# A change to a kernel

A Trainium2 kernel in raw Bass. Each change is traced through the code before it is run; then its result is given, and at the end why.

## The inputs

From the reference program:

~~~python
kernel_name = 'mk_xattn_ffn_d2_seqx_r4_d4caa7'
~~~

The reference program's inputs, by name, type and shape:

~~~text
x: float32 [32, 112, 256]
ctx_1024: float32 [32, 375, 256]
L0_xattn_Wk: float32 [256, 256]
L0_xattn_Wv: float32 [256, 256]
L0_xattn_bv: float32 [256]
L0_xattn_Wq: float32 [256, 256]
L0_xattn_bq: float32 [256]
L0_xattn_Wo: float32 [256, 256]
L0_xattn_bo: float32 [256]
L0_ffn_gate_kernel: float32 [256, 16]
L0_ffn_gate_bias: float32 [16]
L0_ffn_w_gate: float32 [16, 256, 128]
L0_ffn_w_up: float32 [16, 256, 128]
L0_ffn_w_down: float32 [16, 128, 256]
L0_ffn_sw_gate: float32 [256, 256]
L0_ffn_sw_up: float32 [256, 256]
L0_ffn_sw_down: float32 [256, 256]
L1_xattn_Wq: float32 [256, 256]
L1_xattn_bq: float32 [256]
L1_xattn_Wk: float32 [256, 256]
L1_xattn_bk: float32 [256]
L1_xattn_Wv: float32 [256, 256]
L1_xattn_bv: float32 [256]
L1_xattn_Wo: float32 [256, 256]
L1_xattn_bo: float32 [256]
L1_ffn_ew: float32 [6, 3]
L1_ffn_act_w: float32 [6]
L1_ffn_We: float32 [20, 256, 256]
L1_ffn_be: float32 [20, 256]
L1_ffn_Wq: float32 [6, 256, 256]
L1_ffn_Wk: float32 [6, 256, 256]
L1_ffn_Wv: float32 [6, 256, 256]
L1_ffn_Wo: float32 [6, 256, 256]
L1_ffn_ln_g: float32 [256]
L1_ffn_ln_b: float32 [256]
~~~

## The kernel

This version passes the check below. Parts that the changes do not touch are left out, as marked.

~~~python
from contextlib import ExitStack
import concourse.bass as bass
import numpy as np
from concourse import mybir
ALU = mybir.AluOpType
ACT = mybir.ActivationFunctionType
AX = mybir.AxisListType.X
F32 = mybir.dt.float32
BF16 = mybir.dt.bfloat16
I32 = mybir.dt.int32
P = 128
B, S, D = 32, 112, 256
SC = 375
NT, CT = 3, 125
NB = 4
T = NB * S
G = B // NB
DC = D // P
E, M = 16, 128
NG, GE = 4, 4
XH, XD = 16, 16
NODES, PREV = 6, 5
FH, FD = 8, 32
STRIPS = 4
L0_EPS, DAG_EPS = 1e-5, 1e-6
MASKED = -1e30
DAG = []
_at = 0
for _c in range(NODES):
    _n = min(_c + 1, PREV)
    DAG.append(((_c - 1, _at + _n - 1), (_c - _n, _at), (_c - _n + _n // 2, _at + _n // 2)))
    _at += _n
# ... lines 33 to 38 stand in the diff
SETS, _n = [], 0
for _w in range(WINDOWS):
    SETS.append([(_n + i, *s) for i, s in enumerate(window_sets(_w))])
    _n += len(SETS[-1])
def lag(w):
# ... lines 44 to 59 stand in the diff
    with ExitStack() as ctx:
        def sb(name, shape, dt=F32):
            return ctx.enter_context(nc.sbuf_tensor(name, shape, dt))
        def sem(name):
            return ctx.enter_context(nc.semaphore(name))
        bank = [ctx.enter_context(nc.psum_tensor(f"bank{i}", [P, 512], F32)) for i in range(8)]
        x2_dram = nc.dram_tensor("x2_scratch", [B * S, D], F32, kind="Internal").ap()
        x_wq, x_wk, x_wv, x_wo = (sb(f"x_w{n}", [P, DC, D]) for n in "qkvo")
        f_edge = sb("f_edge", [P, NODES, DC, D])
        f_wq = sb("f_wq", [P, NODES, DC, D])
        f_kk = sb("f_kk", [P, NODES, DC, D])
        f_vv = sb("f_vv", [P, NODES, DC, D])
        f_wo = sb("f_wo", [P, NODES, DC, D])
        ident = sb("ident", [P, P])
        causal = sb("causal", [S, S])
# ... lines 75 to 78 left out
        bo1 = sb("bo1", [S, D])
        ln_g = sb("ln_g", [S, D])
        ln_b = sb("ln_b", [S, D])
        half_mask = sb("half_mask", [P, 2])
        bq0 = sb("bq0", [P, DC])
        raw_bq0, raw_bv0 = sb("raw_bq0", [P, DC]), sb("raw_bv0", [P, DC])
        bq1, bk1, bv1 = sb("bq1", [P, DC]), sb("bk1", [P, DC]), sb("bv1", [P, DC])
        bq1_half = sb("bq1_half", [P, 2, DC])
        ewc = sb("ewc", [P, NODES, 3])
        actw = sb("actw", [P, NODES])
        be_in = sb("be_in", [P, 3, NODES, DC])
        be_q = sb("be_q", [P, NODES, DC])
        be_kv = sb("be_kv", [P, 2, NODES, DC])
# ... lines 92 to 94 left out
        def cut(*shape):
            n = int(np.prod(shape))
            v = arena[:, at[0]:at[0] + n]
            at[0] += n
            assert at[0] <= ARENA, at[0]
            names = "abcd"[:len(shape)]
            if len(shape) == 1:
                return v
            return v.rearrange(f"p ({' '.join(names)}) -> p {' '.join(names)}", **dict(zip(names, shape)))
# ... lines 104 to 114 left out
        xg, xn, x1, xb = cut(NB, D), cut(NB, D), cut(NB, D), cut(NB, D)
# ... lines 116 to 134 left out
        yg, x3 = cut(NB, D), cut(NB, D)
        cT = cut(DC, T)
        node = [cut(DC, T) for _ in range(NODES + 1)]
        keys = cut(DC, NB, STRIPS, S)
        qhT = cut(2, DC, T)
        aT = cut(DC, T)
        vx = cut(2, NB, D)
        vv = cut(NB, D)
        SLOTS = 3
# ... lines 144 to 150 stand in the diff
        mv = sb("mv", [S, NB, 2])
        rs_v, rs_y, rs_t = sb("rs_v", [S, NB]), sb("rs_y", [S, NB]), sb("rs_t", [S, NB])
        RING = 8
        nmax, nbias = sb("nmax", [S, RING, NB]), sb("nbias", [S, RING, NB])
        rsum, rinv = sb("rsum", [S, RING, NB]), sb("rinv", [S, RING, NB])
        setup_loaded = sem("setup_loaded")
        fused = sem("fused")
        fused_copied = sem("fused_copied")
        loaded = sem("loaded")
        inputs_used = sem("inputs_used")
        vec = sem("vec")
        norm_ready = sem("norm_ready")
        turned = sem("turned")
        xnT_ready = sem("xnT_ready")
        q_ps, q_ready = sem("q_ps"), sem("q_ready")
# ... lines 166 to 168 left out
        o_ps, o_ready = sem("o_ps"), sem("o_ready")
        out_ps = sem("out_ps")
        bias_added = sem("bias_added")
        logit_ps, sig_ready = sem("logit_ps"), sem("sig_ready")
        comb_ready, combT_ps, combT_ready = sem("comb_ready"), sem("combT_ps"), sem("combT_ready")
        gu_ps, th_ready = sem("gu_ps"), sem("th_ready")
        h1_done, h2_done = sem("h1_done"), sem("h2_done")
        cb_ps, inter_ready, down_ps = sem("cb_ps"), sem("inter_ready"), sem("down_ps")
        k_ps, k_ready = sem("k_ps"), sem("k_ready")
        v_ps, v_ready = sem("v_ps"), sem("v_ready")
        e_ps, e_ready = sem("e_ps"), sem("e_ready")
        rinv_ready, normed = sem("rinv_ready"), sem("normed")
        x3_ready, node_ready = sem("x3_ready"), sem("node_ready")
# ... lines 182 to 187 stand in the diff
            q_ps, q_ready, s_ps, max_ready, exp_done, t_ps, t_copied, o_ps, o_ready, out_ps,
# ... lines 189 to 213 stand in the diff
                for s in per_iteration:
                    sp.sem_clear(s)
                for s in engines or (go_pe, go_act, go_dve, go_pool):
                    sp.sem_inc(s, 1)
            n = [0]
            def load(dst, src):
                n[0] += 16
                sp.dma_start(dst, src).then_inc(setup_loaded, 16)
# ... lines 222 to 283 left out
            with sp.Fori(0, G - 1) as g:
# ... lines 285 to 287 left out
                sp.wait_ge(loaded, LOADS)
                release()
            store_group(G - 1, x2_dram, xn)
            def load_group2(g):
                sp.dma_start(yg[0:S], x2_dram[bass.ds(g * T, T), :].rearrange("(b s) d -> s b d", s=S)).then_inc(loaded, 16)
                for c in range(DC):
                    sp.dma_start(cT[:, c].rearrange("p (b s) -> p b s", b=NB),
                                 a["ctxT"][c * P:(c + 1) * P, bass.ds(g * NB * SC, NB * SC)].rearrange(
                                     "p (b s) -> p b s", b=NB)[:, :, 0:S]).then_inc(loaded, 16)
            release(go_pool)
            sp.wait_ge(result, 1)
# ... lines 299 to 318 stand in the diff
            pe.wait_ge(setup_loaded, counts["setup"])
            jobs = [(wq0, wk0), (wv0, wo0)] + [(weT[:, i], wkv[:, i]) for i in range(2 * NODES)]
            for i, (lhsT, rhs) in enumerate(jobs):
# ... lines 322 to 346 left out
            def go():
                pe.wait_ge(go_pe, 1)
                pe.sem_clear(go_pe)
            def turn(k):
# ... lines 351 to 370 left out
            with pe.Fori(0, G):
# ... lines 372 to 407 left out
                for k in range(E + 3):
# ... lines 409 to 429 left out
                    if k >= 1:
                        pe.wait_ge(inter_ready, k)
                        for b in range(NB):
                            last = mm(bank[b // 2][0:S, (b % 2) * D:(b % 2 + 1) * D],
                                      inter[:, (k - 1) % 2, b * S:(b + 1) * S], w_down[:, k - 1, :],
                                      start=(k == 1 and b % 2 == 0), stop=(k == E + 2), skip_group_check=True)
                        last.then_inc(down_ps, 1)
            readouts = []
            def next_bank(s, n):
                if len(readouts) >= 3:
                    pe.wait_ge(*readouts[-3])
                readouts.append((s, n))
                return bank[PROJECTION_BANKS[(len(readouts) - 1) % 3]]
            def project_half(bk, w, xT, h, done):
                for o in range(DC):
                    for i in range(DC):
# ... lines 446 to 508 stand in the diff
                                                       node[NODES][:, i, h * TH + b * S:h * TH + (b + 1) * S], ident[:, :])
                    last.then_inc(fin_ps, 1)
            def scores(w, n, c, b, par):
                if n >= 3:
                    pe.wait_ge(exp_done, n - 2)
                last = mm(bank[n % 3][0:S, 0:T], qhT[:, par, c, b * S:(b + 1) * S],
                          keys[:, c, b].rearrange("p j s -> p (j s)"), start=True, stop=(w >= 2))
                if w < 2:
                    last = mm(bank[n % 3][0:S, 0:T], ident_h[0:S],
                              causal_h[0:S], start=False, stop=True)
                last.then_inc(s_ps, 1)
# ... lines 520 to 527 left out
            def weigh(w, n, c, b, par):
                pe.wait_ge(t_copied, n + 1)
                for j in range(STRIPS):
                    col = c * P + 32 * j
                    last = mm(bank[6][32 * j:32 * j + 32, c * TH + b % HB * S:c * TH + (b % HB + 1) * S],
# ... lines 533 to 570 stand in the diff
                act.wait_ge(go_act, 1)
                act.sem_clear(go_act)
            def take_turned(k, dst):
                act.wait_ge(turned, k + 1)
                for c in range(DC):
                    nc.scalar.activation(dst[:, c, :], bank[c][:, 0:T], ACT.Identity).then_inc(xnT_ready, 1)
            with act.Fori(0, G):
                go()
                take_turned(0, xnT)
                for o in range(DC):
                    act.wait_ge(q_ps, o + 1)
                    nc.scalar.activation(qT[:, o, :], bank[2 + o][:, 0:T], ACT.Identity,
                                         bias=bq0[:, o:o + 1]).then_inc(q_ready, 1)
                for b in range(NB):
                    act.wait_ge(max_ready, b + 1)
                    nc.scalar.activation(pr0[0:S, b, :], bank[4 + b][0:S, 0:SC], ACT.Exp, bias=nbias[:, 0, b:b + 1],
                                         scale=float(D) ** -0.5, accum_out=rsum[:, 0, b:b + 1]).then_inc(exp_done, 1)
                act.wait_ge(o_ps, NB)
                for c in range(DC):
                    nc.scalar.activation(oT[:, c, :], bank[2 + c][:, 0:T], ACT.Identity).then_inc(o_ready, 1)
                take_turned(1, xnT)
                act.wait_ge(logit_ps, 1)
                nc.scalar.activation(sig[0:S], bank[2][0:S, 0:NB * E].rearrange("p (b e) -> p b e", b=NB),
                                     ACT.Tanh, scale=0.5).then_inc(sig_ready, 1)
                for k in range(E + 2):
                    act.wait_ge(gu_ps, k + 1)
                    if k >= 2:
# ... lines 598 to 620 stand in the diff
                            n = SETS[w][i][0]
                            act.wait_ge(max_ready, n + 1)
                            if n >= SLOTS:
                                act.wait_ge(normed, n - SLOTS + 1)
                            for j in range(STRIPS):
                                last = nc.scalar.activation(
# ... lines 627 to 638 stand in the diff
            chain = [0]
            def link(ins):
                chain[0] += 1
                ins.then_inc(vec, 1)
                dve.wait_ge(vec, chain[0])
# ... lines 644 to 669 stand in the diff
                V.tensor_scalar(bq1_half[:, par, :], bq1[:], half_mask[:, par:par + 1], None, ALU.mult)
            V.tensor_tensor(be_q[:], be_in[:, 0], ewc[:, :, 0:1].to_broadcast([P, NODES, DC]), ALU.mult)
            dsts = [score0[:], value0[:]] + [f_kk[:, i] for i in range(NODES)] + [f_vv[:, i] for i in range(NODES)]
            for i, dst in enumerate(dsts):
                dve.wait_ge(fused, i + 1)
                V.tensor_copy(dst, bank[i % 8][:, :].rearrange("p (c n) -> p c n", c=DC)).then_inc(fused_copied, 1)
# ... lines 676 to 684 left out
            def route():
# ... lines 686 to 715 left out
                link(V.scalar_tensor_tensor(comb[0:S], rank[0:S], 3.5, s64, ALU.is_lt, ALU.mult))
                link(V.tensor_reduce(csum[0:S], comb[0:S], axis=AX, op=ALU.add))
                link(V.tensor_scalar(csum[0:S], csum[0:S], 1e-20, None, ALU.add))
                link(V.reciprocal(csum[0:S], csum[0:S]))
                V.scalar_tensor_tensor(comb[0:S], comb[0:S], 2.5, csum[0:S].unsqueeze(2).to_broadcast([S, NB, E]),
# ... lines 721 to 727 stand in the diff
                    V.tensor_scalar(nbias[:, 0, b:b + 1], nmax[:, 0, b:b + 1], -float(D) ** -0.5, None,
                                    ALU.mult).then_inc(max_ready, 1)
                for b in range(NB):
# ... lines 731 to 735 left out
                link(V.reciprocal(rinv[:, 0, :], rsum[:, 0, :]))
                dve.wait_ge(bias_added, 1)
                for b in range(NB):
                    dve.wait_ge(out_ps, b // 2 + 1)
                    last = V.scalar_tensor_tensor(x1[0:S, b, :], bank[b // 2][0:S, (b % 2) * D:(b % 2 + 1) * D],
# ... lines 741 to 747 stand in the diff
                    dve.wait_ge(th_ready, k + 1)
                    if k >= 2:
                        dve.wait_ge(inter_ready, k - 1)
                    V.scalar_tensor_tensor(h1[:, k % 2, :], th[:, k % 2, :], 1.0, bank[4 + k % 2][:, 0:T],
                                           ALU.add, ALU.mult).then_inc(h1_done, 1)
# ... lines 753 to 758 left out
                    else:
                        V.scalar_tensor_tensor(h2[:, k % 2, :], h1[:, k % 2, :], 0.5, bank[6 + k % 2][:, 0:T],
                                               ALU.mult, ALU.mult).then_inc(h2_done, 1)
                        dve.wait_ge(h2_done, k - 1)
                        dve.wait_ge(cb_ps, k - 1)
                        V.tensor_tensor(inter[:, k % 2, :], h2[:, k % 2, :], bank[2 + k % 2][:, 0:T], ALU.mult).then_inc(inter_ready, 1)
                    if k == 0:
                        dve.wait_ge(combT_ps, 1)
                        V.tensor_copy(combT[0:E, :], bank[3][0:E, 0:T]).then_inc(combT_ready, 1)
                dve.wait_ge(down_ps, E + 2)
# ... lines 769 to 854 stand in the diff
                            V.tensor_reduce(nbias[:, n % RING, :], bank[n % 3][0:S, 0:T].rearrange(
                                "p (j s) -> p j s", j=STRIPS), axis=AX, op=ALU.max, negate=True).then_inc(max_ready, 1)
                        if 1 <= i <= len(SETS[w]):
                            n = SETS[w][i - 1][0]
                            dve.wait_ge(exp_done, n + 1)
                            if n >= RING:
                                dve.wait_ge(normed, n - RING + 1)
                            V.reciprocal(rinv[:, n % RING, :], rsum[:, n % RING, :]).then_inc(rinv_ready, 1)
                        if i == 1 and w:
# ... lines 864 to 886 stand in the diff
                rows_add(xb, xg, bias0, bias_added)
            go()
            nc.gpsimd.memset(keys[:], 0.0)
# ... lines 890 to 900 stand in the diff
                            pool.wait_ge(t_ps, n - SLOTS + 1)
                        nc.gpsimd.tensor_tensor(
                            pn[0:S, n % SLOTS, :].rearrange("p (j s) -> p j s", j=STRIPS),
# ... lines 904 to 912 stand in the diff
    f = {k: np.asarray(v) for k, v in inputs.items()}
    def t(w):
        return np.swapaxes(w, -1, -2)
    def col(b):
        return t(b.reshape(*b.shape[:-1], DC, P))
# ... lines 918 to 944 left out
~~~

## The check

Each version is built for the chip and then run in the instruction-level simulator with its race detector on. The run must end, and the outputs must be finite and agree with the reference within bounds. A version can fail by a data race, a semaphore race, a deadlock, NaN or inf, wrong values, a read of memory that it has not written, or a refusal by the build. The simulator fills memory that was never written with NaN and refuses most reads of bytes that still belong to an earlier tile.

## Change 1, to the kernel above

~~~diff
--- before.py
+++ after.py
@@ -33,6 +33,7 @@
 HB = NB // 2
 TH = HB * S
 WINDOWS = 2 * (NODES + 1)
+LAST = WINDOWS
 def window_sets(w):
     batches = range(w % 2 * HB, w % 2 * HB + HB)
     return [(c, b, par) for c in range(DC) for b in batches for par in range(2 if w < 2 else 1)]
@@ -44,16 +45,20 @@
     return 3 if w < 2 else 2
 def steps(w):
     return len(SETS[w]) + lag(w)
-def pieces(r):
-    if r <= 0:
-        return {6: ["turn"], 8: ["queries"], 9: ["keys"], 10: ["values"]}
-    if r == 1:
-        return {2: ["out"], 7: ["turn"], 8: ["edge", "keys"], 9: ["queries"], 10: ["values"]}
-    if r == 2:
-        return {2: ["out"], 5: ["turn", "edge", "keys", "queries", "values"]}
-    if r < WINDOWS - 1:
-        return {0: ["keys"], 2: ["out"], 3: ["edge"], 4: ["queries"], 5: ["values"]}
-    return {2: ["out"], 4: ["final"]}
+def pieces(w):
+    if w == 0:
+        return {1: [("out", LAST)], 5: [("turn", 0)], 7: [("final", LAST)],
+                8: [("keys", 0), ("queries", 0)], 9: [("values", 0)]}
+    if w == 1:
+        return {2: [("out", 1)], 7: [("turn", 1)], 8: [("edge", 1), ("keys", 1)], 9: [("queries", 1)], 10: [("values", 1)]}
+    if w == 2:
+        return {2: [("out", 2)], 5: [(name, 2) for name in ("turn", "edge", "keys", "queries", "values")]}
+    if w < WINDOWS - 1:
+        return {0: [("keys", w)], 2: [("out", w)], 3: [("edge", w)], 4: [("queries", w)], 5: [("values", w)]}
+    return {0: [("keys", -1)], 2: [("out", w)], 3: [("values", -1)], 4: [("final", w)], 5: [("turn", -1), ("queries", -1)]}
+ORDER = [piece for w in range(WINDOWS) for i in range(len(SETS[w]) + 3) for piece in pieces(w).get(i, [])]
+NODE_OUTS = [r for name, r in ORDER if name == "out" and (r == LAST or r > 2)]
+NORMS = {LAST: 0, 1: HB, 2: 2 * HB, -1: 3 * HB, WINDOWS - 1: 3 * HB + NB}
 def rows(ap):
     return ap.rearrange("(c p) n -> p c n", p=P)
 def build(nc, a, out):
@@ -144,7 +149,7 @@
         pr, pn = cut(SLOTS, STRIPS * S), cut(SLOTS, STRIPS * S)
         pT = cut(SLOTS, STRIPS * S)
         ynT = cut(DC, T)
-        yn = cut(NB, D)
+        yn, yf = cut(NB, D), cut(NB, D)
         ident_h = cut(S // 2).bitcast(BF16)
         causal_h = cut(STRIPS * S // 2).bitcast(BF16)
         stats = sb("stats", [S, NB, 6])
@@ -182,6 +187,8 @@
         fin_ps = sem("fin_ps")
         result = sem("result")
         stored = sem("stored")
+        result_stored = sem("result_stored")
+        yf_free = sem("yf_free")
         go_pe, go_act, go_dve, go_pool = sem("go_pe"), sem("go_act"), sem("go_dve"), sem("go_pool")
         per_iteration = [
             setup_loaded, fused, fused_copied, loaded, inputs_used, vec, norm_ready, turned, xnT_ready,
@@ -189,25 +196,17 @@
             bias_added, logit_ps, sig_ready, comb_ready, combT_ps, combT_ready, gu_ps, th_ready, h1_done,
             h2_done, cb_ps, inter_ready, down_ps, k_ps, k_ready, v_ps, v_ready, e_ps, e_ready,
             rinv_ready, normed, x3_ready, node_ready, fin_ps, result, stored,
+            yf_free,
         ]
         counts = {}
         block = ctx.enter_context(nc.Block())
         PROJECTION_BANKS = (4, 5, 7)
-        order = [(name, r) for r in range(-1, WINDOWS + 1) for names in pieces(r).values() for name in names]
         def projection_bank(name, r):
-            return bank[PROJECTION_BANKS[order.index((name, r)) % 3]]
-        def key_strips(engine, r, bk, strips):
-            h, c = 1 - r % 2, (r - 1) // 2
-            for j, o in [(j, o) for j in strips for o in range(DC)]:
-                p = slice(32 * j, 32 * j + 32)
-                dst = keys[p, o, h * HB:(h + 1) * HB, j, :]
-                src = bk[p, o * TH:(o + 1) * TH].rearrange("p (b s) -> p b s", b=HB)
-                bias = bk1[p, o:o + 1] if r <= 0 else be_kv[p, 0, c, o:o + 1]
-                scale = 1.0 if r <= 0 else ewc[p, c, 1:2]
-                if engine is nc.scalar:
-                    engine.activation(dst, src, ACT.Identity, bias=bias, scale=scale).then_inc(k_ready, 1)
-                else:
-                    engine.tensor_scalar(dst, src, scale, bias, ALU.mult, ALU.add).then_inc(k_ready, 1)
+            return bank[PROJECTION_BANKS[ORDER.index((name, r)) % 3]]
+        def nth(name, r, alone):
+            return 1 if alone else [q for what, q in ORDER if what == name].index(r) + 1
+        def nth_node(r, alone):
+            return 1 if alone else NODE_OUTS.index(r) + 1
         @block.sync
         def _(sp):
             def release(*engines):
@@ -299,20 +298,39 @@
             LOADS2 = 16 * (1 + DC)
             load_group2(0)
             sp.wait_ge(loaded, LOADS2)
+            release(go_pe, go_act, go_dve)
+            for s in (k_ready, v_ready, q_ready):
+                sp.wait_ge(s, 1)
             release()
-            def store_halves(g):
-                for h in range(2):
-                    sp.wait_ge(result, h + 1)
-                    sp.dma_start(out[bass.ds(g * T + h * TH, TH), :].rearrange("(b s) d -> s b d", s=S),
-                                 x3[0:S, h * HB:(h + 1) * HB]).then_inc(stored, 16)
-                sp.wait_ge(stored, 32)
-            with sp.Fori(0, G - 1) as g:
+            def store_half(g, h):
+                sp.dma_start(out[bass.ds(g * T + h * TH, TH), :].rearrange("(b s) d -> s b d", s=S),
+                             yf[0:S, h * HB:(h + 1) * HB]).then_inc(result_stored, 16)
+            def group2(g, first, last):
+                if not first:
+                    sp.wait_ge(result, 1)
+                    store_half(g - 1, 1)
                 sp.wait_ge(inputs_used, 1)
-                load_group2(g + 1)
-                store_halves(g)
-                sp.wait_ge(loaded, LOADS2)
+                if last:
+                    sp.sem_inc(loaded, LOADS2)
+                else:
+                    load_group2(g + 1)
+                if not first:
+                    sp.wait_ge(result_stored, 32)
+                    sp.sem_clear(result_stored)
+                sp.sem_inc(yf_free, 1)
+                sp.wait_ge(result, 2)
+                store_half(g, 0)
+                for s, name in ((k_ready, "keys"), (v_ready, "values"), (q_ready, "queries")):
+                    sp.wait_ge(s, nth(name, -1, False))
+                sp.wait_ge(o_ready, WINDOWS)
                 release()
-            store_halves(G - 1)
+            group2(0, True, False)
+            with sp.Fori(1, G - 1) as g:
+                group2(g, False, False)
+            group2(G - 1, False, True)
+            sp.wait_ge(result, 1)
+            store_half(G - 1, 1)
+            sp.wait_ge(result_stored, 32)
         @block.tensor
         def _(pe):
             mm = nc.tensor.matmul
@@ -446,63 +464,60 @@
                         last = mm(bk[:, o * TH:(o + 1) * TH], w[:, i, o * P:(o + 1) * P], xT[:, i, h * TH:(h + 1) * TH],
                                   start=(i == 0), stop=(i == DC - 1))
                 last.then_inc(done, 1)
-            def piece(name, r):
+            def project_half_tokens(bk, xT, w, h, done):
+                for b in range(HB):
+                    for i in range(DC):
+                        last = mm(bk[0:S, b * D:(b + 1) * D], xT[:, i, h * TH + b * S:h * TH + (b + 1) * S], w[:, i, :],
+                                  start=(i == 0), stop=(i == DC - 1))
+                last.then_inc(done, 1)
+            def piece(name, r, alone=False):
                 h = 1 - r % 2
                 c = (r - 1) // 2
+                n = nth(name, r, alone)
                 if name == "keys":
-                    bk = next_bank(k_ready, DC * STRIPS * (r + 2))
-                    if r <= 0:
-                        project_half(bk, x_wk, cT, h, k_ps)
-                    else:
-                        project_half(bk, f_kk[:, c], node[DAG[c][1][0] + 1], h, k_ps)
+                    bk = next_bank(k_ready, n)
+                    w, src = (x_wk, cT) if r <= 0 else (f_kk[:, c], node[DAG[c][1][0] + 1])
+                    project_half(bk, w, src, h, k_ps)
                 elif name == "values":
-                    bk = next_bank(v_ready, 2 * (r + 2) if r <= 0 else 4 + r)
-                    src, w = (cT, x_wv) if r <= 0 else (node[DAG[c][2][0] + 1], f_vv[:, c])
+                    bk = next_bank(v_ready, n)
+                    w, src = (x_wv, cT) if r <= 0 else (f_vv[:, c], node[DAG[c][2][0] + 1])
+                    project_half_tokens(bk, src, w, h, v_ps)
+                elif name == "turn":
+                    bk = next_bank(xnT_ready, n)
                     for b in range(HB):
-                        for i in range(DC):
-                            last = mm(bk[0:S, b * D:(b + 1) * D], src[:, i, h * TH + b * S:h * TH + (b + 1) * S],
-                                      w[:, i, :], start=(i == 0), stop=(i == DC - 1))
-                    last.then_inc(v_ps, 1)
-                elif name == "turn":
-                    bk = next_bank(xnT_ready, r + 2)
-                    for b in range(HB):
-                        pe.wait_ge(norm_ready, HB * (r + 1) + b + 1)
+                        if r:
+                            pe.wait_ge(norm_ready, (0 if alone else NORMS[r]) + b + 1)
                         for i in range(DC):
                             last = nc.tensor.transpose(bk[:, i * TH + b * S:i * TH + (b + 1) * S],
                                                        yn[0:S, h * HB + b, i * P:(i + 1) * P], ident[0:S, 0:S])
                     last.then_inc(turned, 1)
                 elif name == "queries":
+                    bk = next_bank(q_ready, n)
                     if r <= 0:
-                        bk = next_bank(q_ready, 2 * DC * (r + 2))
-                        pe.wait_ge(xnT_ready, r + 2)
+                        pe.wait_ge(xnT_ready, nth("turn", r, alone))
                         project_half(bk, x_wq, ynT, h, q_ps)
                     else:
-                        bk = next_bank(q_ready, 4 * DC + r)
-                        pe.wait_ge(e_ready, DC * r)
+                        pe.wait_ge(e_ready, nth("edge", r, alone))
                         project_half(bk, f_wq[:, c], node[c + 1], h, q_ps)
                 elif name == "edge":
-                    bk = next_bank(e_ready, DC * r)
+                    bk = next_bank(e_ready, n)
                     if r <= 2:
-                        pe.wait_ge(xnT_ready, r + 2)
+                        pe.wait_ge(xnT_ready, nth("turn", r, alone))
                     else:
-                        pe.wait_ge(node_ready, DC * (r - 2))
+                        pe.wait_ge(node_ready, nth_node(r, alone))
                     project_half(bk, f_edge[:, c], node[c], h, e_ps)
                 elif name == "out":
+                    if r < LAST:
+                        pe.wait_ge(o_ready, r)
                     if r <= 2:
                         bk = next_bank(x3_ready, r)
-                        pe.wait_ge(o_ready, DC * r)
-                        for b in range(HB):
-                            for i in range(DC):
-                                last = mm(bk[0:S, b * D:(b + 1) * D], aT[:, i, h * TH + b * S:h * TH + (b + 1) * S],
-                                          x_wo[:, i, :], start=(i == 0), stop=(i == DC - 1))
-                        last.then_inc(out_ps, 1)
+                        project_half_tokens(bk, aT, x_wo, h, out_ps)
                     else:
-                        bk = next_bank(node_ready, DC * (r - 2))
-                        pe.wait_ge(o_ready, DC * r)
+                        bk = next_bank(node_ready, nth_node(r, alone))
                         project_half(bk, f_wo[:, c - 1], aT, h, out_ps)
                 elif name == "final":
-                    bk = next_bank(norm_ready, HB * (r - 8))
-                    pe.wait_ge(node_ready, DC * (r - 2))
+                    bk = next_bank(norm_ready, (0 if alone else NORMS[r]) + HB)
+                    pe.wait_ge(node_ready, nth_node(r, alone))
                     for b in range(HB):
                         for i in range(DC):
                             last = nc.tensor.transpose(bk[0:S, b * D + i * P:b * D + (i + 1) * P],
@@ -533,38 +548,39 @@
                               vx[0:S, par, b, col:col + 32] if w < 2 else vv[0:S, b, col:col + 32],
                               pT[0:S, n % SLOTS, j * S:(j + 1) * S], start=(par == 0), stop=(par == 1 or w >= 2))
                 last.then_inc(o_ps, 1)
-            phase = 2
+            go()
+            for name in ("keys", "values", "turn", "queries"):
+                readouts.clear()
+                piece(name, -1, alone=True)
             with pe.Fori(0, G):
                 readouts.clear()
                 go()
-                for names in pieces(-1).values():
-                    piece(names[0], -1)
                 for w in range(WINDOWS):
                     sets = SETS[w]
-                    pe.wait_ge(k_ready, DC * STRIPS * (w + 1))
-                    pe.wait_ge(q_ready, 2 * DC * (w + 1) if w <= 1 else 4 * DC + w - 1)
+                    if w:
+                        pe.wait_ge(k_ready, w)
+                        pe.wait_ge(q_ready, w)
                     for i in range(steps(w)):
                         t, o = i - lag(w), i - lag(w) - 1
                         if i == 0 and w:
                             turn_probs(SETS[w - 1][-1][0])
-                        if o == 0:
-                            pe.wait_ge(v_ready, 2 * (w + 1) if w <= 1 else 4 + w - 1)
-                            if w >= 1:
-                                pe.wait_ge(o_ready, DC * w)
+                        if o == 0 and w:
+                            pe.wait_ge(v_ready, w)
+                            pe.wait_ge(o_ready, w)
                         if o >= 0:
                             weigh(w, *sets[o])
-                        if i < len(sets):
-                            scores(w, *sets[i])
                         if i == 1 and w:
                             weigh(w - 1, *SETS[w - 1][-1])
                         if 0 <= t < len(sets) - 1:
                             turn_probs(sets[t][0])
-                        for name in pieces(w).get(i, []):
-                            piece(name, w)
+                        for name, r in pieces(w).get(i, []):
+                            piece(name, r)
                 turn_probs(SETS[-1][-1][0])
                 weigh(WINDOWS - 1, *SETS[-1][-1])
-                piece("out", WINDOWS)
-                piece("final", WINDOWS)
+            go()
+            readouts.clear()
+            piece("out", LAST, alone=True)
+            piece("final", LAST, alone=True)
         @block.scalar
         def _(act):
             def go():
@@ -598,23 +614,38 @@
                         act.wait_ge(h1_done, k - 1)
                     nc.scalar.activation(th[:, k % 2, :], bank[4 + k % 2][:, 0:T], ACT.Tanh,
                                          scale=0.5).then_inc(th_ready, 1)
-            def evacuate(name, r):
+            def take_keys(r, alone=False):
+                h, c = 1 - r % 2, (r - 1) // 2
+                bk = projection_bank("keys", r)
+                act.wait_ge(k_ps, nth("keys", r, alone))
+                for j, o in [(j, o) for j in range(STRIPS) for o in range(DC)]:
+                    p = slice(32 * j, 32 * j + 32)
+                    last = nc.scalar.activation(
+                        keys[p, o, h * HB:(h + 1) * HB, j, :], bk[p, o * TH:(o + 1) * TH].rearrange("p (b s) -> p b s", b=HB),
+                        ACT.Identity, bias=bk1[p, o:o + 1] if r <= 0 else be_kv[p, 0, c, o:o + 1],
+                        scale=1.0 if r <= 0 else ewc[p, c, 1:2])
+                last.then_inc(k_ready, 1)
+            def take_values(r):
+                h, c = 1 - r % 2, (r - 1) // 2
+                act.wait_ge(v_ps, nth("values", r, False))
+                nc.scalar.activation(vv[0:S, h * HB:(h + 1) * HB, :],
+                                     projection_bank("values", r)[0:S, :].rearrange("p (b d) -> p b d", b=HB),
+                                     ACT.Identity, scale=ewc[0:S, c, 2:3]).then_inc(v_ready, 1)
+            def take_queries(r, alone=False):
                 h = 1 - r % 2
-                bk = projection_bank(name, r)
-                if name == "keys":
-                    act.wait_ge(k_ps, r + 2)
-                    key_strips(nc.scalar, r, bk, (0, 1))
-                elif name == "queries" and r <= 0:
-                    act.wait_ge(q_ps, r + 2)
-                    for o in range(DC):
-                        for par in range(2):
-                            nc.scalar.activation(qhT[:, par, o, h * TH:(h + 1) * TH], bk[:, o * TH:(o + 1) * TH],
-                                                 ACT.Identity, scale=half_mask[:, par:par + 1],
-                                                 bias=bq1_half[:, par, o:o + 1]).then_inc(q_ready, 1)
+                bk = projection_bank("queries", r)
+                act.wait_ge(q_ps, nth("queries", r, alone))
+                for o in range(DC):
+                    for par in range(2):
+                        last = nc.scalar.activation(qhT[:, par, o, h * TH:(h + 1) * TH], bk[:, o * TH:(o + 1) * TH],
+                                                    ACT.Identity, scale=half_mask[:, par:par + 1],
+                                                    bias=bq1_half[:, par, o:o + 1])
+                last.then_inc(q_ready, 1)
+            go()
+            take_keys(-1, alone=True)
+            take_queries(-1, alone=True)
             with act.Fori(0, G):
                 go()
-                for names in pieces(-1).values():
-                    evacuate(names[0], -1)
                 for w in range(WINDOWS):
                     for i in range(steps(w) + 1):
                         if i < len(SETS[w]):
@@ -627,12 +658,16 @@
                                     pr[0:S, n % SLOTS, j * S:(j + 1) * S], bank[n % 3][0:S, j * S:(j + 1) * S], ACT.Exp,
                                     bias=nbias[:, n % RING, j:j + 1], accum_out=rsum[:, n % RING, j:j + 1])
                             last.then_inc(exp_done, 1)
-                        if i == 2:
-                            for name in pieces(w).get(0, []):
-                                evacuate(name, w)
-                        if i >= 2:
-                            for name in pieces(w).get(i - 1, []):
-                                evacuate(name, w)
+                        due = pieces(w).get(0, []) if i == 2 else []
+                        due = due + (pieces(w).get(i - 1, []) if i >= 2 else [])
+                        for name, r in due:
+                            if name == "keys":
+                                take_keys(r)
+                            elif name == "values" and r > 0:
+                                take_values(r)
+                            elif name == "queries" and r <= 0:
+                                take_queries(r)
+            go()
         @block.vector
         def _(dve):
             V = nc.vector
@@ -644,26 +679,36 @@
             def go():
                 dve.wait_ge(go_dve, 1)
                 dve.sem_clear(go_dve)
-                chain[0] = 0
-            def layernorm(dst, src, eps, k, n=NB):
-                if k:
-                    dve.wait_ge(norm_ready, n * k)
+                chain[0] = normalized[0] = 0
+            normalized = [0]
+            def norm_stats(src):
+                n = src.shape[1]
+                if normalized[0]:
+                    dve.wait_ge(norm_ready, normalized[0])
                 for b in range(n):
                     last = V.bn_stats(stats[:, b, :], src[0:S, b, :])
                 link(last)
                 for b in range(n):
                     last = V.bn_aggr(mv[:, b, :], stats[:, b, :])
                 link(last)
-                link(V.tensor_scalar(rs_v[:], mv[:, :, 1], eps, None, ALU.add))
-                link(V.tensor_single_scalar(rs_y[:].bitcast(I32), rs_v[:].bitcast(I32), 1, ALU.arith_shift_right))
-                link(V.tensor_scalar(rs_y[:].bitcast(I32), rs_y[:].bitcast(I32), -1.0, float(0x5F3759DF), ALU.mult, ALU.add))
+            def norm_rsqrt(eps, n):
+                v, y, t = rs_v[:, 0:n], rs_y[:, 0:n], rs_t[:, 0:n]
+                link(V.tensor_scalar(v, mv[:, 0:n, 1], eps, None, ALU.add))
+                link(V.tensor_single_scalar(y.bitcast(I32), v.bitcast(I32), 1, ALU.arith_shift_right))
+                link(V.tensor_scalar(y.bitcast(I32), y.bitcast(I32), -1.0, float(0x5F3759DF), ALU.mult, ALU.add))
                 for _ in range(3):
-                    link(V.tensor_tensor(rs_t[:], rs_v[:], rs_y[:], ALU.mult))
-                    link(V.scalar_tensor_tensor(rs_t[:], rs_t[:], -0.5, rs_y[:], ALU.mult, ALU.mult))
-                    link(V.scalar_tensor_tensor(rs_y[:], rs_t[:], 1.5, rs_y[:], ALU.add, ALU.mult))
-                for b in range(n):
+                    link(V.tensor_tensor(t, v, y, ALU.mult))
+                    link(V.scalar_tensor_tensor(t, t, -0.5, y, ALU.mult, ALU.mult))
+                    link(V.scalar_tensor_tensor(y, t, 1.5, y, ALU.add, ALU.mult))
+            def norm_apply(dst, src):
+                for b in range(src.shape[1]):
                     V.tensor_scalar(dst[0:S, b, :], src[0:S, b, :], mv[:, b, 0:1], rs_y[:, b:b + 1],
                                     ALU.subtract, ALU.mult).then_inc(norm_ready, 1)
+                normalized[0] += src.shape[1]
+            def layernorm(dst, src, eps):
+                norm_stats(src)
+                norm_rsqrt(eps, src.shape[1])
+                norm_apply(dst, src)
             dve.wait_ge(setup_loaded, counts["setup"])
             link(V.tensor_scalar(half_mask[:], half_mask[:], float(XD) ** -0.5, None, ALU.mult))
             for par in range(2):
@@ -721,7 +766,7 @@
                                        ALU.mult, ALU.mult).then_inc(comb_ready, 1)
             with dve.Fori(0, G):
                 go()
-                layernorm(xn, xg, L0_EPS, 0)
+                layernorm(xn, xg, L0_EPS)
                 for b in range(NB):
                     dve.wait_ge(s_ps, b + 1)
                     link(V.tensor_reduce(nmax[:, 0, b:b + 1], bank[4 + b][0:S, 0:SC], axis=AX, op=ALU.max))
@@ -741,7 +786,7 @@
                                                   rinv[:, 0, b:b + 1], xb[0:S, b, :], ALU.mult, ALU.add)
                 last.then_inc(inputs_used, 1)
                 dve.wait_ge(inputs_used, 1)
-                layernorm(xn, x1, L0_EPS, 1)
+                layernorm(xn, x1, L0_EPS)
                 dve.wait_ge(sig_ready, 1)
                 route()
                 for k in range(E + 2):
@@ -769,86 +814,87 @@
                 for h in range(2):
                     V.tensor_tensor(xn[0:S, 2 * h:2 * h + 2, :], bank[h][0:S, :].rearrange("p (b d) -> p b d", b=2),
                                     x1[0:S, 2 * h:2 * h + 2, :], ALU.add).then_inc(result, 1)
-            def evacuate(name, r):
+            def evacuate(name, r, alone=False):
                 h = 1 - r % 2
                 c = (r - 1) // 2
                 bk = projection_bank(name, r)
                 batches, cols = slice(h * HB, (h + 1) * HB), slice(h * TH, (h + 1) * TH)
                 by_batch = bk[0:S, :].rearrange("p (b d) -> p b d", b=HB)
                 by_chunk = bk[:, 0:T].rearrange("p (c s) -> p c s", c=DC)
-                if name == "keys":
-                    dve.wait_ge(k_ps, r + 2)
-                    key_strips(V, r, bk, (2, 3))
-                elif name == "values":
-                    dve.wait_ge(v_ps, r + 2)
-                    if r <= 0:
-                        for par in range(2):
-                            halves = "p (s w d) -> p s w d"
-                            V.tensor_copy(
-                                vx[0:S, par, batches, :].rearrange("p b n -> p (b n)").rearrange(halves, w=2, d=XD)[:, :, par, :],
-                                bk[0:S, :].rearrange(halves, w=2, d=XD)[:, :, par, :]).then_inc(v_ready, 1)
-                    else:
-                        V.tensor_scalar(vv[0:S, batches, :], by_batch, ewc[0:S, c, 2:3], None,
-                                        ALU.mult).then_inc(v_ready, 1)
+                if name == "values" and r <= 0:
+                    dve.wait_ge(v_ps, nth(name, r, alone))
+                    for par in range(2):
+                        halves = "p (s w d) -> p s w d"
+                        last = V.tensor_copy(
+                            vx[0:S, par, batches, :].rearrange("p b n -> p (b n)").rearrange(halves, w=2, d=XD)[:, :, par, :],
+                            bk[0:S, :].rearrange(halves, w=2, d=XD)[:, :, par, :])
+                    last.then_inc(v_ready, 1)
                 elif name == "turn":
-                    dve.wait_ge(turned, r + 2)
+                    dve.wait_ge(turned, nth(name, r, alone))
                     V.tensor_copy((ynT if r <= 0 else node[0])[:, :, cols], by_chunk).then_inc(xnT_ready, 1)
                 elif name == "queries" and r >= 1:
-                    dve.wait_ge(q_ps, r + 2)
+                    dve.wait_ge(q_ps, nth(name, r, alone))
                     V.tensor_scalar(qhT[:, 0, :, cols], by_chunk, float(FD) ** -0.5, None, ALU.mult).then_inc(q_ready, 1)
                 elif name == "edge":
                     dve.wait_ge(e_ps, r)
                     for o in range(DC):
-                        V.tensor_scalar(node[c + 1][:, o, cols], by_chunk[:, o, :], ewc[:, c, 0:1],
-                                        be_q[:, c, o:o + 1], ALU.mult, ALU.add).then_inc(e_ready, 1)
+                        last = V.tensor_scalar(node[c + 1][:, o, cols], by_chunk[:, o, :], ewc[:, c, 0:1],
+                                               be_q[:, c, o:o + 1], ALU.mult, ALU.add)
+                    last.then_inc(e_ready, 1)
                 elif name == "out":
-                    dve.wait_ge(out_ps, r)
+                    dve.wait_ge(out_ps, nth(name, r, alone))
                     if r <= 2:
-                        dve.wait_ge(bias_added, 1)
+                        dve.wait_ge(bias_added, r)
                         V.tensor_tensor(x3[0:S, batches, :], by_batch, x3[0:S, batches, :], ALU.add).then_inc(x3_ready, 1)
                         dve.wait_ge(x3_ready, r)
-                        layernorm(yn[:, batches], x3[:, batches], L0_EPS, r + 1, HB)
+                        layernorm(yn[:, batches], x3[:, batches], L0_EPS)
                     else:
                         for o in range(DC):
-                            V.scalar_tensor_tensor(node[c][:, o, cols], by_chunk[:, o, :], actw[:, c - 1:c],
-                                                   node[c][:, o, cols], ALU.mult, ALU.add).then_inc(node_ready, 1)
+                            last = V.scalar_tensor_tensor(node[c][:, o, cols], by_chunk[:, o, :], actw[:, c - 1:c],
+                                                          node[c][:, o, cols], ALU.mult, ALU.add)
+                        last.then_inc(node_ready, 1)
             def take_output(r):
                 h, c = 1 - r % 2, (r - 1) // 2
                 dve.wait_ge(o_ps, SETS[r - 1][-1][0] + 1)
                 for o in range(DC):
                     bias = bv1[:, o:o + 1] if r <= 2 else be_kv[:, 1, c - 1, o:o + 1]
-                    V.tensor_scalar(aT[:, o, h * TH:(h + 1) * TH], bank[6][:, o * TH:(o + 1) * TH], bias, None,
-                                    ALU.add).then_inc(o_ready, 1)
+                    last = V.tensor_scalar(aT[:, o, h * TH:(h + 1) * TH], bank[6][:, o * TH:(o + 1) * TH], bias, None,
+                                           ALU.add)
+                last.then_inc(o_ready, 1)
             def copy_probs(n):
                 dve.wait_ge(t_ps, n + 1)
                 if n >= SLOTS:
                     dve.wait_ge(o_ps, n - SLOTS + 1)
                 V.tensor_copy(pT[0:S, n % SLOTS, :], bank[3][0:S, 0:T]).then_inc(t_copied, 1)
-            def finish(r):
+            def finish(r, alone=False):
                 h = 1 - r % 2
                 batches = slice(h * HB, (h + 1) * HB)
-                dve.wait_ge(fin_ps, r - 12)
+                dve.wait_ge(fin_ps, nth("final", r, alone))
+                if r < LAST:
+                    dve.wait_ge(yf_free, 1)
                 src = projection_bank("final", r)[0:S, :].rearrange("p (b d) -> p b d", b=HB)
-                layernorm(yn[:, batches], src, DAG_EPS, r - 9, HB)
-                dve.wait_ge(norm_ready, HB * (r - 8))
-                link(V.tensor_tensor(yn[0:S, batches], yn[0:S, batches], ln_g[:].unsqueeze(1).to_broadcast([S, HB, D]),
+                layernorm(yf[:, batches], src, DAG_EPS)
+                dve.wait_ge(norm_ready, normalized[0])
+                link(V.tensor_tensor(yf[0:S, batches], yf[0:S, batches], ln_g[:].unsqueeze(1).to_broadcast([S, HB, D]),
                                      ALU.mult))
-                dve.wait_ge(bias_added, 3)
-                V.tensor_tensor(x3[0:S, batches], yn[0:S, batches], x3[0:S, batches], ALU.add).then_inc(result, 1)
+                if r < LAST:
+                    dve.wait_ge(bias_added, 3)
+                V.tensor_tensor(yf[0:S, batches], yf[0:S, batches], x3[0:S, batches], ALU.add).then_inc(result, 1)
+            go()
+            layernorm(yn, yg, L0_EPS)
+            for name in ("values", "turn"):
+                evacuate(name, -1, alone=True)
             with dve.Fori(0, G):
                 go()
-                for h in range(2):
-                    layernorm(yn[:, h * HB:(h + 1) * HB], yg[:, h * HB:(h + 1) * HB], L0_EPS, h, HB)
-                for names in pieces(-1).values():
-                    evacuate(names[0], -1)
                 for w in range(WINDOWS):
                     for i in range(steps(w) + 1):
                         t = i - lag(w)
                         if i == 0 and w:
                             copy_probs(SETS[w - 1][-1][0])
-                        if i >= 2:
-                            for name in pieces(w).get(i - 1, []):
-                                evacuate(name, w)
+                        due = pieces(w).get(0, []) if i == 2 else []
+                        due = due + (pieces(w).get(i - 1, []) if i >= 2 else [])
+                        for name, r in due:
+                            evacuate(name, r)
                         if i < len(SETS[w]):
                             n = SETS[w][i][0]
                             dve.wait_ge(s_ps, n + 1)
@@ -864,23 +910,31 @@
                             take_output(w)
                         if 0 <= t < len(SETS[w]) - 1:
                             copy_probs(SETS[w][t][0])
-                        if i == 3:
-                            for name in pieces(w).get(0, []):
-                                evacuate(name, w)
-                            if w == 2:
-                                V.tensor_copy(rs_t[:, 0:1], rs_y[:, 0:1]).then_inc(inputs_used, 1)
+                        if (w, i) == (0, 9):
+                            finish(LAST)
+                        if (w, i) == (2, 4):
+                            V.tensor_copy(rs_t[:, 0:1], rs_y[:, 0:1]).then_inc(inputs_used, 1)
+                        if (w, i) == (WINDOWS - 4, 2):
+                            dve.wait_ge(loaded, 16 * (1 + DC))
+                            norm_stats(yg)
+                        if (w, i) == (WINDOWS - 3, 2):
+                            norm_rsqrt(L0_EPS, NB)
+                        if (w, i) == (WINDOWS - 2, 2):
+                            norm_apply(yn, yg)
+                        if (w, i) == (WINDOWS - 1, 5):
+                            finish(WINDOWS - 1)
                 copy_probs(SETS[-1][-1][0])
-                take_output(WINDOWS)
-                finish(WINDOWS - 1)
-                evacuate("out", WINDOWS)
-                finish(WINDOWS)
+                take_output(LAST)
+            go()
+            evacuate("out", LAST, alone=True)
+            finish(LAST, alone=True)
         @block.gpsimd
         def _(pool):
             def go():
                 pool.wait_ge(go_pool, 1)
                 pool.sem_clear(go_pool)
-            def rows_add(dst, src, bias, done, n=NB):
-                nc.gpsimd.tensor_tensor(dst[0:S], src[0:S], bias[:].unsqueeze(1).to_broadcast([S, n, D]),
+            def rows_add(dst, src, bias, done):
+                nc.gpsimd.tensor_tensor(dst[0:S], src[0:S], bias[:].unsqueeze(1).to_broadcast([S, NB, D]),
                                         ALU.add).then_inc(done, 1)
             with pool.Fori(0, G):
                 go()
@@ -890,11 +944,21 @@
             nc.gpsimd.memset(vx[0:S], 0.0)
             nc.gpsimd.tensor_copy(ident_h[0:S], ident[0:S, 0:S])
             nc.gpsimd.tensor_copy(causal_h[0:S].rearrange("p (j s) -> p j s", j=STRIPS),
-                                  causal[:].unsqueeze(1).to_broadcast([S, STRIPS, S])).then_inc(result, 1)
+                                  causal[:].unsqueeze(1).to_broadcast([S, STRIPS, S]))
+            for tile in (aT, node[NODES], x3):
+                last = nc.gpsimd.memset(tile[:], 0.0)
+            last.then_inc(result, 1)
+            def half_rows(dst, src, bias, h):
+                batches = slice(h * HB, (h + 1) * HB)
+                nc.gpsimd.tensor_tensor(dst[0:S, batches], src[0:S, batches], bias[:].unsqueeze(1).to_broadcast([S, HB, D]),
+                                        ALU.add).then_inc(bias_added, 1)
             with pool.Fori(0, G):
                 go()
-                rows_add(x3, yg, bo1, bias_added)
+                half_rows(x3, yg, bo1, 0)
                 for w in range(WINDOWS):
+                    if w == 1:
+                        pool.wait_ge(result, 1)
+                        half_rows(x3, yg, bo1, 1)
                     for n, *_ in SETS[w]:
                         pool.wait_ge(rinv_ready, n + 1)
                         if n >= SLOTS:
@@ -904,9 +968,9 @@
                             pr[0:S, n % SLOTS, :].rearrange("p (j s) -> p j s", j=STRIPS),
                             rinv[:, n % RING, :].unsqueeze(2).to_broadcast([S, STRIPS, S]), ALU.mult).then_inc(normed, 1)
                     if w in (2, 3):
-                        h = w - 2
-                        pool.wait_ge(norm_ready, HB * (3 + h))
-                        rows_add(x3[:, h * HB:(h + 1) * HB], x3[:, h * HB:(h + 1) * HB], ln_b, bias_added, HB)
+                        pool.wait_ge(norm_ready, NORMS[w - 1] + HB)
+                        half_rows(x3, x3, ln_b, w - 2)
+            go()
 def kernel(**inputs):
     from concourse import bacc
     from concourse.bass_utils import run_bass_kernel_spmd
~~~

### Trace

1. Hunks in order.
 - `LAST = 14`; `pieces(w)` re-keyed; `ORDER`, `NODE_OUTS` and `NORMS` added.
 - `yf` is cut from the arena. Semaphores `result_stored` and `yf_free` are added.
 - `projection_bank` now indexes `ORDER`; `nth` and `nth_node` are added; `key_strips` is gone.
 - SP: a prologue release, `store_half`, `group2`.
 - PE: `piece(..., alone)`, a prologue of four pieces for r = -1, and an epilogue of out and final for LAST.
 - ACT: `take_keys`, `take_values`, `take_queries`. DVE: split layernorm, `finish` into `yf`, prologue and epilogue. Pool: three memsets and `half_rows`.

2. `ORDER` by hand.
 - w=0 gives out LAST, turn 0, final LAST, keys 0, queries 0, values 0 (indices 0 to 5).
 - w=1 gives six (6 to 11) and w=2 gives six (12 to 17).
 - w=3..12 give five each (18 to 67).
 - w=13 gives keys -1 (68), out 13 (69), values -1 (70), final 13 (71), turn -1 (72), queries -1 (73).
 - With `PROJECTION_BANKS = (4, 5, 7)`: keys -1 is bank 7, values -1 bank 5, turn -1 bank 4, queries -1 bank 5, out LAST bank 4, final LAST bank 7.

3. Do producer and consumer agree on these banks inside the loop? PE clears `readouts` at each trip and issues pieces in `ORDER` order. `next_bank` returns `bank[PROJECTION_BANKS[(len(readouts) - 1) % 3]]`, so piece k gets index k % 3, the same as `projection_bank`. All keys fit `steps(w)` (11 for w<2, 6 otherwise). The loop body agrees.

4. Do they agree in the prologue? PE runs `readouts.clear()` and then `piece(name, -1, alone=True)` for each of keys, values, turn and queries. After each clear the list length becomes 1, so `next_bank` returns bank 4 every time. `next_bank` lies outside every hunk and has no `alone` argument.
 - ACT's `take_keys(-1, alone=True)` reads `projection_bank("keys", -1)`, which is bank 7.
 - DVE's values evacuation reads bank 5.
 - Turn reads bank 4, which agrees.
 - `take_queries(-1)` reads bank 5.
 So the group 0 half 0 keys, values and queries are taken from banks that the prologue never wrote.

5. What do those stale banks hold? The setup jobs wrote all 512 columns of `bank[i % 8]`. Phase 1 later put `bank[4 + k % 2][:, 0:T]` and `bank[6 + k % 2][:, 0:T]` there, T = 448. Bank 7 is read over 448 columns and bank 5 over up to 512. Everything was written earlier and is ordinary matmul output, so the reads are finite and not of unwritten memory. Keys, values and queries for window 0 of group 0 become functions of gate/up data.

6. Is the mismatch also a race? ACT waits `k_ps` and then reads bank 7 while PE writes bank 4. DVE waits `v_ps` and then reads bank 5. The Trainium skill's PSUM page makes collisions a matter of the same bank and quadrant; these banks differ. PE overwrites bank 4 keys with values and then with turn, all on one engine, and nobody reads the first two. Queries overwrite bank 4 only after `pe.wait_ge(xnT_ready, 1)`, which follows DVE's turn read. SP waits for `k_ready`, `v_ready` and `q_ready` before `release()`, so loop writes to banks 5 and 7 come after the stale reads. Overlap of DVE and ACT reads on bank 5 also does not arise: queries follow `xnT_ready`, which DVE increments after its values copy.

7. Epilogue: one `readouts.clear()`, then out LAST takes bank 4 and final LAST takes the second entry, bank 5. DVE reads out from bank 4, correct. `finish(LAST, alone=True)` reads `projection_bank("final", LAST)`, bank 7. The last loop user of bank 7 is index 71, final 13, so half 1 of the last group normalises the half 0 result already stored. That gives a second finite error, in group 7's output rows.

8. Does anything stop the run before the comparison? Deadlock: the prologue DVE makes `norm_ready` reach 4 where PE needs 2, then waits `v_ps` 1 and `turned` 1. ACT needs `k_ps` 1 and `q_ps` 1. Each arrives. In the loop, `k_ready`, `q_ready` and `v_ready` counts for w equal pieces 0..w-1, so w increments by window w; the new once-per-piece increments match.

9. `NORMS`: DVE's order is finish(LAST) to 2, out 1 to 4, out 2 to 6, `norm_apply(yn, yg)` to 10, finish(13) to 12. The PE bases 0, 2, 4, 6, 10 agree. `normalized` resets in `go()` with the cleared semaphore. No other layernorm runs between w=10 and w=12, so `mv` and `rs_y` survive.

10. `yf` reuse: `store_half(g, 0)` follows `result` 2, `store_half(g, 1)` follows `result` 1 of the next trip. SP waits `result_stored` 32 (16 from each trip) before `yf_free`, and finish(13) waits `yf_free`. The first dummy finish(LAST) reads zeroed `aT`, `node[NODES]` and `x3`; epsilon keeps its reciprocal root finite, and its result is not stored.

11. Reload: `inputs_used` rises at (2, 4) after out 2 waited `bias_added` 2, so Pool is done with both halves of `yg`. `cT`'s last readers, keys 0 and values 0, precede it through `v_ps`. `norm_stats(yg)` waits `loaded`. Pool rewrites `x3` half 1 only after `result` 1, which closes the read by finish(LAST).

12. Build: `yf` adds 4096 bytes per partition; the arena constant is left out, so no total can be formed. The new operands are fp32 in SBUF, with PSUM reads only from ACT and DVE, so no operand rule is broken.

13. Weighing: the prologue mismatch (bank 4 written, 7 and 5 read) and the epilogue mismatch (5 written, 7 read) hold on every schedule, raise no hazard and give finite data. Steps 6 and 8 to 11 found no race or hang ahead of them. The forecast is that the run ends and groups 0 and 7 disagree with the reference.

Verdict before the run: it gives wrong values (chance of passing: 4 in 100).

### Result

The version deadlocked.

~~~text
DeadlockException: Deadlock detected!
simulate(): machine quiescent with 57 timeline(s) still parked — deadlock:
  core 0 I-1207: parked on SemWait { wait: SyncWait { sync_type: semaphore, id: 139, ant_name: Some("normed"), wait_mode: sem_ge_imm, wait_value: Some(1), wait_reg: None }, receive_overhead_ns: 29 }
  core 0 I-2494: parked on SemWait { wait: SyncWait { sync_type: semaphore, id: 112, ant_name: Some("max_ready"), wait_mode: sem_ge_imm, wait_value: Some(1), wait_reg: None }, receive_overhead_ns: 8 }
[cut]
~~~

## Trying a fix

The printed message shows two of 57 parked timelines; the rest is cut. `max_ready` at least 1 matches ScalarE's wait for set 0 in window 0. VectorE raises `max_ready` there only after `dve.wait_ge(s_ps, n + 1)`, and only `scores` raises `s_ps` in this phase. The change deleted its sole call, `scores(w, *sets[i])`. Without it no exponential and no Pool product follows; the wait for `normed` at least 1 likely belongs to `turn_probs`, whose lines are left out. The call must return; it can stand after `weigh(w, *sets[o])`, where it stood. The bank mismatches of steps 4 and 7 are real too: single pieces must use the banks of `projection_bank`. Seeding `readouts` with `ORDER.index(...) % 3` entries gives them and adds no wait.

~~~diff
--- before.py
+++ after.py
@@ -551,5 +551,5 @@
             go()
             for name in ("keys", "values", "turn", "queries"):
-                readouts.clear()
+                readouts[:] = [None] * (ORDER.index((name, -1)) % 3)
                 piece(name, -1, alone=True)
             with pe.Fori(0, G):
@@ -570,4 +570,6 @@
                         if o >= 0:
                             weigh(w, *sets[o])
+                        if i < len(sets):
+                            scores(w, *sets[i])
                         if i == 1 and w:
                             weigh(w - 1, *SETS[w - 1][-1])
@@ -579,7 +581,7 @@
                 weigh(WINDOWS - 1, *SETS[-1][-1])
             go()
-            readouts.clear()
-            piece("out", LAST, alone=True)
-            piece("final", LAST, alone=True)
+            for name in ("out", "final"):
+                readouts[:] = [None] * (ORDER.index((name, LAST)) % 3)
+                piece(name, LAST, alone=True)
         @block.scalar
         def _(act):
~~~

Each window again raises `s_ps` once per set, so `max_ready`, `exp_done` and `normed` can advance. The prologue now writes banks 7, 5, 4 and 5, and the epilogue 4 and 7, as their readers expect. Reusing bank 5 for queries is safe, because `xnT_ready` follows VectorE's read of the values. At most two placeholders precede a piece, so none is waited on. The remaining risk is a race across trips or in left-out lines; the printed counts agree, so a pass is likely. Chance of passing: 85 in 100.

The patched version passed the check.

The pass confirms that the run ends, with outputs within bounds, once the `scores` call and the two `readouts` edits are in together; the patched version was not run on a chip. The patch cures the fault and gives up no part of the change. The two `readouts` edits make the prologue and epilogue banks agree with `projection_bank`; no run tested them apart from the call. That `turn_probs` owns the `normed` wait is, as the try says, a guess at left-out lines.

## Why change 1 failed

The rule comes from the code: a wait on a count that no instruction raises never ends. The Trainium skill's page on debugging hangs names an unsatisfiable set of semaphore waits as a usual cause of a kernel hang, so a chip would hang too (not run). Before the change, the deleted call supplied one `s_ps` increment for each set.

The trace in hindsight. No step visited the deleted call. Step 1 names for PE only `piece(..., alone)`, a prologue and an epilogue, and misses the minus lines `if i < len(sets):` and `scores(w, *sets[i])`. Step 8 then asked what could stop the run, but followed only `norm_ready`, `v_ps`, `turned`, `k_ps`, `q_ps` and the window counts of `k_ready`, `q_ready` and `v_ready`. It left `s_ps` without a look for its producer. So step 13's forecast that the run ends, with groups 0 and 7 wrong, is false. Searching the new PE loop for a caller of `scores` would have found none.

Steps 9 to 11 and 13 rest on a loop that never passes window 0. The bank mismatch of steps 4 and 7 is right from the code, but the deadlock came before any output could be compared; its effect alone was not run. The patched version lacks it, because each single piece starts from a `readouts` list whose length selects the bank that its reader uses.

To carry over. When a loop body is rewritten, list each removed call with the semaphore it raises, and find the remaining producer of every count that other engines still wait for, before weighing the values computed.
